# A change to a kernel

A Trainium2 kernel in raw Bass. Each change is traced through the code before it is run; then its result is given, and at the end why.

## The inputs

From the reference program:

~~~python
kernel_name = 'mk_metaformer_d1_conv_nchw384_r2_8828d5'
~~~

The reference program's inputs, by name, type and shape:

~~~text
x: float32 [1, 192, 128, 128]
L0_conv_spatial_interaction: float32 [1, 1, 128, 128]
L0_conv_ln_w: float32 [192]
L0_conv_ln_b: float32 [192]
L0_conv_w_qkv: float32 [576, 192]
L0_conv_w_dw: float32 [576, 1, 3, 3]
L0_conv_w_proj: float32 [192, 192]
L0_conv_temperature: float32 [8, 1, 1]
L0_ffn_gate_w: float32 [192, 4]
L0_ffn_gate_b: float32 [4]
L0_ffn_w1: float32 [4, 192, 768]
L0_ffn_b1: float32 [4, 768]
L0_ffn_w2: float32 [4, 768, 192]
L0_ffn_b2: float32 [4, 192]
~~~

## The kernel

This version passes the check below. Parts that the changes do not touch are left out, as marked.

~~~python
import concourse.bass as bass
from concourse import mybir
from contextlib import ExitStack
FP32 = mybir.dt.float32
F32R = mybir.dt.float32r
ALU = mybir.AluOpType
ACT = mybir.ActivationFunctionType
AX = mybir.AxisListType.X
C = 192
H = W = 128
ROWS = 4
TOK = ROWS * W
NB = H // ROWS
CA = 128
CB = C - CA
# ... lines 16 to 18 left out
E = 4
HID = 4 * C
CH = HID // 128
NCH = E * CH
LAG = 2
ZT = [(0, 128), (128, 128), (256, 128), (384, G2), (480, G2)]
QK = 3
KX = 3
PE_TAPS = [0, 1, 2]
# ... lines 28 to 31 left out
class Step:
# ... lines 33 to 50 left out
    def within(self, lo, hi):
        return not self.static or lo <= self.val <= hi
def wait(eng, sem, value):
    if isinstance(value, int) and value <= 0:
        return
    eng.wait_ge(sem, value)
# ... lines 57 to 65 left out
def build(nc, x, spat, ln_w, ln_b, w_qkv, w_dw, w_proj, temperature, gate_w, gate_b, w1, b1, w2, b2, out):
    top = ExitStack()
    with top:
        def sb(stack, name, shape, dt=FP32):
            return stack.enter_context(nc.sbuf_tensor(name, shape, dt))
        def sem(name):
            return top.enter_context(nc.semaphore(name))
# ... lines 73 to 78 left out
        ident = sb(top, "ident", [128, 128])
        w1_ah = sb(top, "w1_ah", [CA, NCH * 128], F32R)
        w1_al = sb(top, "w1_al", [CA, NCH * 128], F32R)
        w1_ch = sb(top, "w1_ch", [128, NCH * 128], F32R)
# ... lines 83 to 91 stand in the diff
        mt = sb(top, "mt", [G2, 2, C])
        xh_a = sb(top, "xh_a", [CA, 2, TOK], F32R)
        xl_a = sb(top, "xl_a", [CA, 2, TOK], F32R)
        x_c = sb(top, "x_c", [128, 2, TOK], F32R)
        tn = sb(top, "tn", [128, ROWS, 2 * 128])
        xtok = sb(top, "xtok", [128, 2, ROWS, C])
        stat = sb(top, "stat", [128, 2, ROWS, 6])
        mv = sb(top, "mv", [128, 2, ROWS, 2])
# ... lines 100 to 105 left out
        with p1:
# ... lines 107 to 146 left out
            ld_w = sem("ld_w")
            ld_zero = sem("ld_zero")
            ld_x = [sem("ld_x0"), sem("ld_x1")]
            ld_s = [sem("ld_s0"), sem("ld_s1")]
            st_xt = [sem("st_xt0"), sem("st_xt1")]
            st_v = sem("st_v")
            ld_e = sem("ld_e")
            e_hi, e_lo = sem("e_hi"), sem("e_lo")
            const = sem("const")
            su_v, su_t, su_a = sem("su_v"), sem("su_t"), sem("su_a")
            xt_t, xt_a = sem("xt_t"), sem("xt_a")
            stats = sem("stats")
            r_link, r_ok = sem("r_link"), sem("r_ok")
            tn_ok, tn_dup = sem("tn_ok"), sem("tn_dup")
            ac_t = sem("ac_t")
            hi_ok, lo_ok = sem("hi_ok"), sem("lo_ok")
            z_t, z_a = sem("z_t"), sem("z_a")
            carry = sem("carry")
            dw_t, dw_l = sem("dw_t"), [sem(f"dw_l{ct}") for ct in range(QK)]
            qs_ok, sq_ok = sem("qs_ok"), sem("sq_ok")
            q_t, q_a, gr_t = sem("q_t"), sem("q_a"), sem("gr_t")
            row_z = sem("row_z")
            at_v, at_t, at_a, at_p = sem("at_v"), sem("at_t"), sem("at_a"), sem("at_p")
            FIRST, LAST, LO, HI = -2, NB + 2, 3, NB - 6
            def slots(n):
                if n.static and n.val == 0:
                    return 1, ROWS
                if n.static and n.val == NB:
                    return 0, 1
# ... lines 176 to 182 stand in the diff
                    if b.within(0, NB - 1):
                        wait(sp, xt_t, b.val - 1)
                        cols = bass.ds(b.val * TOK, TOK)
                        sp.dma_start(xc_a[:, b.par, :], x_view[0:CA, cols]).then_inc(ld_x[b.par], 16)
                        sp.dma_start(xc_b[:, b.par, :], x_view[CA:C, cols]).then_inc(ld_x[b.par], 16)
                n_w = [0]
                def load_w(dst, src):
                    n_w[0] += 1
                    sp.dma_start(dst, src).then_inc(ld_w, 16)
                load_x(Step(0, 0))
                for ct, (o, m) in enumerate(ZT):
                    load_w(wn[0:m, ct, :], w_qkv[o:o + m, :])
                load_w(lnw_bb[:, :], ln_w.rearrange("(a c) -> a c", a=1).to_broadcast([128, C]))
                load_w(lnb_bb[:, :], ln_b.rearrange("(a c) -> a c", a=1).to_broadcast([128, C]))
                dw_rows = w_dw.rearrange("o a y x -> o (a y x)")
                load_w(wdw[:, :, :], dw_rows[0:QK * 128, :].rearrange("(t p) k -> p t k", p=128))
                load_w(wdw_v[:, :, :], dw_rows[2 * C:3 * C, :].rearrange("(t p) k -> p t k", p=G2))
# ... lines 200 to 218 stand in the diff
                w2_rows = w2.rearrange("e (m p) d -> p (e m) d", p=128)
                def stage_piece(n):
                    wait(sp, e_lo, n)
                    if n == 0:
                        dst = stage[:, :].rearrange("p (e h) -> p e h", e=E)
                        sp.dma_start(dst, w1_rows[0:CA]).then_inc(ld_e, 32)
                    elif n == 1:
                        for o in (0, CB):
                            dst = stage[o:o + CB, :].rearrange("p (e h) -> p e h", e=E)
                            sp.dma_start(dst, w1_rows[CA:C]).then_inc(ld_e, 16)
                    else:
                        k = NCH // 2
                        dst = stage[:, 0:k * C].rearrange("p (m d) -> p m d", d=C)
                        sp.dma_start(dst, w2_rows[:, (n - 2) * k:(n - 1) * k, :]).then_inc(ld_e, 32)
                def step(i):
                    load_x(i + 4)
                    b = i + 2
                    if b.within(0, NB - 1):
                        sp.wait_ge(xt_a, 2 * b.val + 2)
# ... lines 238 to 240 left out
                    if n.within(0, NB):
                        wait(sp, qs_ok, QK * (n.val - 1))
# ... lines 243 to 247 left out
                    if i.within(0, NB - 1):
                        sp.wait_ge(z_a, 5 * i.val + 5)
# ... lines 250 to 253 left out
                steps(sp, step, FIRST, LAST, LO, HI)
                for n in range(1, 4):
                    stage_piece(n)
                sp.wait_ge(ld_zero, 32)
                for p in (0, 1):
                    sp.wait_ge(st_xt[p], 16 * NB // 2)
# ... lines 260 to 266 stand in the diff
                nc.gpsimd.memset(zwin[1][:, :, :, :], 0.0).then_inc(const, 1)
# ... lines 268 to 284 stand in the diff
                def step(i):
                    n = i - 1
                    if n.within(0, NB):
# ... lines 288 to 291 left out
                        for ct in range(QK):
                            pool.wait_ge(dw_l[ct], n_dve * (n.val + 1))
                            nc.gpsimd.tensor_tensor(qs[:, n.par, ct, lo:hi, :], acc[:, ct, lo:hi, :],
                                                    s_bc[:, n.par, lo:hi, :], ALU.mult).then_inc(qs_ok, 1)
                    b = i + 2
                    if b.within(0, NB - 1):
# ... lines 298 to 300 left out
                        base = links * b.val
                        def link(k, ins):
                            ins.then_inc(r_link, 1)
                            pool.wait_ge(r_link, base + k)
# ... lines 305 to 313 left out
                        nc.gpsimd.tensor_tensor(rstd[:, b.par, :], t[2], t[1], ALU.mult).then_inc(r_ok, 1)
# ... lines 315 to 322 left out
                nc.gpsimd.tensor_scalar(n2[:, 1, :], pw[:, 0, 0:QK], -1.0, 0.0, ALU.mult, ALU.add).then_inc(at_p, 1)
                pool.wait_ge(at_p, 1)
                nc.gpsimd.tensor_tensor(n2[:, 2, :], n2[:, 0, :], n2[:, 1, :], ALU.pow).then_inc(at_p, 1)
# ... lines 326 to 334 stand in the diff
                    nc.scalar.activation(wq_ch[:, o:o + m], zb[ct % 2][:, 128:128 + m], ACT.Copy).then_inc(su_a, 1)
                act.wait_ge(su_t, 11)
                nc.scalar.activation(s_tok[:, :], db[0][:, 0:128], ACT.Copy).then_inc(su_a, 1)
# ... lines 338 to 344 stand in the diff
                        c = ROWS * n.val - 1 + t
                        act.wait_ge(q_t, c + 1)
                        wait(act, gr_t, c - 1)
                        nc.scalar.activation(qk_tok[:, t % 2, :], qb[:, 0:2 * C], ACT.Copy).then_inc(q_a, 1)
# ... lines 349 to 363 left out
                def step(i):
                    if i.within(0, NB - 1):
                        act.wait_ge(ac_t, 2 * i.val + 1)
                        wait(act, z_t, 5 * i.val)
                        nc.scalar.activation(xh_a[:, 0, :], tp[0][:, :], ACT.Copy).then_inc(hi_ok, 1)
                        act.wait_ge(ac_t, 2 * i.val + 2)
                        nc.scalar.activation(x_c[:, 0, :], tp[1][:, :], ACT.Copy).then_inc(hi_ok, 1)
# ... lines 371 to 411 left out
                for n in range(4):
# ... lines 413 to 418 left out
                    nc.scalar.activation(dst, src, ACT.Copy).then_inc(e_hi, 1)
                act.wait_ge(at_t, 1)
                nc.scalar.activation(rn_row[:, :], db[0][0:QK, 0:128], ACT.Copy).then_inc(at_a, 1)
                act.wait_ge(at_t, 2)
                nc.scalar.activation(rb[:, :], db[1][0:G2, 0:2 * C], ACT.Copy).then_inc(at_a, 1)
                act.wait_ge(at_v, 12)
                for g in (0, 1):
                    nc.scalar.activation(attn[:, 2, g, :], attn[:, 1, g, :], ACT.Exp, bias=acol[:, 2, g:g + 1],
                                         accum_out=acol[:, 3, g:g + 1]).then_inc(at_a, 1)
# ... lines 428 to 431 left out
            def _(dve):
                dve.wait_ge(ld_w, 16 * N_LD_W)
                n_v = [0]
                def link(ins):
                    n_v[0] += 1
                    ins.then_inc(su_v, 1)
                    dve.wait_ge(su_v, n_v[0])
                for ct, (o, m) in enumerate(ZT):
                    nc.vector.tensor_tensor(wp[0:m, ct, 0:C], wn[0:m, ct, :], lnw_bb[0:m, :], ALU.mult)
# ... lines 441 to 455 stand in the diff
                    if n.within(0, NB - 1):
                        dve.wait_ge(z_a, 5 * n.val + QK)
                    wait(dve, carry, n.val)
                    if n.static and n.val == NB:
                        dve.wait_ge(row_z, 1)
                def tap(n, ct, k):
# ... lines 462 to 471 left out
                    nc.vector.scalar_tensor_tensor(
                        out=a, in0=zwin[n.par][:, ct, ky + lo:ky + hi, kx:kx + W],
                        scalar=wdw[:, ct, DVE_TAPS[k]:DVE_TAPS[k] + 1], in1=before, op0=ALU.mult, op1=ALU.add).then_inc(dw_l[ct], 1)
                def step(i):
                    if i.within(0, NB - 1):
                        dve.wait_ge(hi_ok, 2 * i.val + 1)
                        nc.vector.tensor_tensor(xl_a[:, 0, :], tp[0][:, :], xh_a[:, 0, :].bitcast(FP32), ALU.subtract).then_inc(lo_ok, 1)
# ... lines 479 to 510 left out
                    if b.within(0, NB - 1):
                        dve.wait_ge(su_v, n_v[0] + b.val + 1)
# ... lines 513 to 521 left out
                for n in range(4):
# ... lines 523 to 528 left out
                    nc.vector.tensor_tensor(dst, src, hi.bitcast(FP32), ALU.subtract).then_inc(e_lo, 1)
# ... lines 530 to 536 left out
                for g in (0, 1):
                    nc.vector.tensor_tensor(attn[:, 0, g, :], rb[:, G2 * g:G2 * g + G2], ident[0:G2, 0:G2], ALU.mult).then_inc(at_v, 1)
                dve.wait_ge(at_v, 5)
                nc.vector.reduce_sum(acol[:, 0, :], attn[:, 0, :, :], AX).then_inc(at_v, 1)
                dve.wait_ge(at_v, 6)
# ... lines 542 to 548 stand in the diff
                dve.wait_ge(at_v, 9)
                nc.vector.tensor_tensor(attn[:, 1, :, :].rearrange("p g c -> p (g c)"), attn[:, 0, :, :].rearrange("p g c -> p (g c)"),
                                        mask[:, :, :, :].rearrange("p g h c -> p (g h c)"), ALU.add).then_inc(at_v, 1)
# ... lines 552 to 554 left out
                nc.vector.tensor_scalar(acol[:, 2, :], acol[:, 4, :], -1.0, None, ALU.mult).then_inc(at_v, 1)
                dve.wait_ge(at_a, 4)
                nc.vector.reciprocal(acol[:, 5, :], acol[:, 3, :]).then_inc(at_v, 1)
                dve.wait_ge(at_v, 13)
                for g in (0, 1):
# ... lines 560 to 570 stand in the diff
                for g in (0, 1):
# ... lines 572 to 580 stand in the diff
                        if n.within(0, NB - 1):
                            pe.wait_ge(z_a, 5 * n.val + QK)
                        wait(pe, carry, n.val)
# ... lines 584 to 618 left out
                def z(i, ct):
# ... lines 620 to 625 left out
                    ops = [(wq_ah, xh_a), (wq_al, xh_a), (wq_ah, xl_a), (wq_ch, x_c), (wq_cl, x_c)]
# ... lines 627 to 629 left out
                def step(i):
# ... lines 631 to 674 left out
                    if i.within(0, NB - 1):
                        for ct in range(1, 5):
                            z(i, ct)
                steps(pe, step, FIRST, LAST, LO, HI)
# ... lines 679 to 685 stand in the diff
                pe.wait_ge(at_v, 15)
                for g in (0, 1):
                    last = nc.tensor.matmul(db[0][0:G2, g * C:g * C + C], attn[:, 3, g, :], wpt[:, g, :], start=True, stop=True)
                last.then_inc(at_t, 1)
        p2 = ExitStack()
        with p2:
            vwin = sb(p2, "vwin", [G2, 2, 2, 6, W + 2])
            vd = sb(p2, "vd", [G2, 2, ROWS, W])
            y_acc = sb(p2, "y_acc", [128, 2, ROWS, 2 * C])
            hf = sb(p2, "hf", [128, 3, TOK])
            hh = sb(p2, "hh", [128, 3, TOK], F32R)
            hl = sb(p2, "hl", [128, 3, TOK], F32R)
            fin = sb(p2, "fin", [128, ROWS, C])
            fin_a = sb(p2, "fin_a", [CA, TOK])
            fin_b = sb(p2, "fin_b", [CB, TOK])
            sc = sb(p2, "sc", [128, 8, ROWS, E])
            cmp_ = sb(p2, "cmp", [128, 4, ROWS, E, E])
            col = sb(p2, "col", [128, 6, ROWS])
# ... lines 704 to 711 stand in the diff
            c2 = sem("c2")
            ld_xt = [sem("ld_xt0"), sem("ld_xt1")]
            ld_v = [sem("ld_v0"), sem("ld_v1")]
            st_out = sem("st_out")
# ... lines 716 to 731 stand in the diff
                done = (E * s.val + e) * (CH - 1 + ROWS) + m + 1
                return done + (ROWS - 1 if t is None else t) if m == CH - 1 else done
            def buffer_free(eng, i, k):
                old = (i, k - 3) if k >= 3 else (i - 1, k - 3 + NCH)
                if old[0].within(0, NB - 1):
                    eng.wait_ge(y_t, second_done(*old))
            blk = p2.enter_context(nc.Block())
            @blk.sync
            def _(sp):
                def load(b):
                    if not b.within(0, NB - 1):
                        return
                    wait(sp, x1_ok, ROWS * (b.val - 1))
                    sp.dma_start(xtok[:, b.par, :, :], xtok_dram[bass.ds(b.val * ROWS, ROWS), :, :].rearrange("r p c -> p r c"))\
                        .then_inc(ld_xt[b.par], 16)
# ... lines 747 to 760 stand in the diff
                sp.wait_ge(st_out, 32 * NB)
            @blk.gpsimd
            def _(pool):
# ... lines 764 to 780 stand in the diff
                        pool.wait_ge(r2_l, b.val + 1)
                        nc.gpsimd.tensor_tensor(rstd[:, 0, :], small[:, 4, :], pw[:, 0, :], ALU.pow).then_inc(r2_ok, 1)
                        pool.wait_ge(g_v, GATE_V * b.val + 3)
                        nc.gpsimd.tensor_tensor(sc[:, 2, :, :], e_base[:, :, :], sc[:, 1, :, :], ALU.pow).then_inc(g_p, 1)
                steps(pool, step, FIRST2, LAST2, LO2, HI2)
            @blk.scalar
            def _(act):
                def chunk(i, k):
# ... lines 789 to 794 left out
                    nc.scalar.activation(hh[:, k % 3, :], hf[:, k % 3, :], ACT.Copy).then_inc(hh_ok, 1)
                def step(i):
                    cur, nxt, old = i.within(0, NB - 1), (i + 1).within(0, NB - 1), (i - 1).within(0, NB - 1)
# ... lines 798 to 826 stand in the diff
                            wait(act, l1, NCH * (b.val - 1))
                            nc.scalar.activation(xh_a[:, b.par, :], mb[0][:, :], ACT.Copy).then_inc(hi2, 1)
                            act.wait_ge(ac2, 2 * b.val + 2)
                            nc.scalar.activation(x_c[:, b.par, :], mb[1][:, :], ACT.Copy).then_inc(hi2, 1)
                steps(act, step, FIRST2, LAST2, LO2, HI2)
            @blk.vector
            def _(dve):
                def tap(b, n):
# ... lines 835 to 840 left out
                    if k == 0:
                        ins = nc.vector.tensor_scalar(vd[:, g, :, :], src, wdw_v[:, g, 0:1], None, ALU.mult)
                    else:
                        dve.wait_ge(vd_l, 18 * b.val + n)
                        ins = nc.vector.scalar_tensor_tensor(out=vd[:, g, :, :], in0=src, scalar=wdw_v[:, g, k:k + 1],
                                                             in1=vd[:, g, :, :], op0=ALU.mult, op1=ALU.add)
                    ins.then_inc(vd_l, 1)
                def expert_sum(s, e):
# ... lines 849 to 855 stand in the diff
                    for t in range(ROWS):
# ... lines 857 to 866 stand in the diff
                    dve.wait_ge(g_v, base + 2)
                    wait(dve, gm_ok, b.val)
                    nc.vector.tensor_tensor(sc[:, 1, :, :], sc[:, 0, :, :], col[:, 0, :, None].to_broadcast([128, ROWS, E]),
                                            ALU.subtract).then_inc(g_v, 1)
                def gate_2(b):
                    p = sc[:, 2, :, :]
                    other = p[:, :, None, :].to_broadcast([128, ROWS, E, E])
                    own = p[:, :, :, None].to_broadcast([128, ROWS, E, E])
                    dve.wait_ge(g_p, b.val + 1)
                    nc.vector.tensor_tensor(cmp_[:, 0], other, own, ALU.is_gt).then_inc(g_l, 1)
                    nc.vector.tensor_tensor(cmp_[:, 1], other, own, ALU.is_equal).then_inc(g_l, 1)
                    nc.vector.reduce_sum(col[:, 1, :], p, AX).then_inc(g_l, 1)
                    yield
                    dve.wait_ge(g_l, GATE_L * b.val + 2)
                    nc.vector.tensor_tensor(cmp_[:, 2], cmp_[:, 1], tri[:, :, :, :], ALU.mult).then_inc(g_l, 1)
                    yield
                    dve.wait_ge(g_l, GATE_L * b.val + 4)
                    nc.vector.tensor_tensor(cmp_[:, 3], cmp_[:, 2], cmp_[:, 0], ALU.add).then_inc(g_l, 1)
                    yield
                    dve.wait_ge(g_l, GATE_L * b.val + 5)
                    nc.vector.reduce_sum(sc[:, 3, :, :], cmp_[:, 3], AX).then_inc(g_l, 1)
                    yield
                    dve.wait_ge(g_l, GATE_L * b.val + 6)
                    nc.vector.scalar_tensor_tensor(out=sc[:, 4, :, :], in0=sc[:, 3, :, :], scalar=1.5, in1=p,
                                                   op0=ALU.is_lt, op1=ALU.mult).then_inc(g_l, 1)
                    yield
                    dve.wait_ge(g_l, GATE_L * b.val + 7)
                    nc.vector.reduce_sum(col[:, 2, :], sc[:, 4, :, :], AX).then_inc(g_l, 1)
                    yield
                    dve.wait_ge(g_l, GATE_L * b.val + 8)
                    nc.vector.scalar_tensor_tensor(out=col[:, 3, :], in0=col[:, 1, :], scalar=EPS_GATE, in1=col[:, 2, :],
                                                   op0=ALU.mult, op1=ALU.add).then_inc(g_l, 1)
                    yield
                    dve.wait_ge(g_l, GATE_L * b.val + 9)
                    nc.vector.reciprocal(col[:, 4, :], col[:, 3, :]).then_inc(g_l, 1)
# ... lines 902 to 913 stand in the diff
                        if m == 0 and e > 0 and cur:
                            expert_sum(i, e - 1)
                        if k == LAG - 1 and old:
                            expert_sum(i - 1, E - 1)
                        if cur:
                            c = NCH * i.val + k
# ... lines 920 to 926 left out
                        if nxt:
# ... lines 928 to 930 left out
                            if k == X1_AT:
                                dve.wait_ge(ld_xt[b.par], 16 * b.half + 16)
                                wait(dve, fin_ok, b.val - 1)
                                for t in range(ROWS):
                                    dve.wait_ge(co_t, 2 * b.val + t // 2 + 1)
                                    nc.vector.scalar_tensor_tensor(
                                        out=y_acc[:, b.par, t, 0:C], in0=mb[t // 2][:, t % 2 * C:t % 2 * C + C],
                                        scalar=s_tok[:, bass.ds(b.val * ROWS + t, 1)], in1=xtok[:, b.par, t, :],
                                        op0=ALU.mult, op1=ALU.add).then_inc(x1_ok, 1)
# ... lines 940 to 948 left out
                            if k == TN_AT:
                                dve.wait_ge(r2_ok, b.val + 1)
                                wait(dve, ac2, 2 * b.val)
                                for t in range(ROWS):
# ... lines 953 to 958 stand in the diff
                                nc.vector.tensor_tensor(x_c[CB:128, b.par, :], mb[1][CB:128, :], x_c[CB:128, b.par, :].bitcast(FP32), ALU.subtract)\
# ... lines 960 to 966 stand in the diff
                def first(i, k):
                    c = NCH * i.val + k
                    if k == 0:
                        pe.wait_ge(lo2, 2 * i.val + 2)
                    wait(pe, gelu, c - 1)
                    ops = [(w1_ah, xh_a), (w1_al, xh_a), (w1_ah, xl_a), (w1_ch, x_c), (w1_cl, x_c)]
                    for n, (w, v) in enumerate(ops):
                        last = nc.tensor.matmul(lb[k % 2][:, :], w[:, k * 128:k * 128 + 128], v[:, i.par, :], start=(n == 0), stop=(n == 4))
                    last.then_inc(l1, 1)
                def second(s, k):
                    c = NCH * s.val + k
                    e, m = divmod(k, CH)
                    ex = E * s.val + e
                    pe.wait_ge(hl_ok, c + 1)
                    for t in range(ROWS):
                        if m == 0:
                            wait(pe, y_v, 4 * (ex - 1) + t + 1)
                        cols = slice(t * 128, t * 128 + 128)
                        nc.tensor.matmul(yb[t][:, 0:2 * C], hh[:, k % 3, cols], w2_hl[:, k, :], start=(m == 0), stop=False, skip_group_check=True)
                        last = nc.tensor.matmul(yb[t][:, 0:C], hl[:, k % 3, cols], w2_hl[:, k, 0:C], start=False, stop=(m == CH - 1), skip_group_check=True)
                        if t == ROWS - 1 or m == CH - 1:
                            last.then_inc(y_t, 1)
                def step(i):
                    cur, nxt, old = i.within(0, NB - 1), (i + 1).within(0, NB - 1), (i - 1).within(0, NB - 1)
# ... lines 991 to 1036 stand in the diff
                            for h in (0, 1):
                                pe.wait_ge((tn2, tn2_dup)[h], b.val + 1)
# ... lines 1039 to 1058 stand in the diff
        "L0_conv_w_proj", "L0_conv_temperature", "L0_ffn_gate_w", "L0_ffn_gate_b", "L0_ffn_w1", "L0_ffn_b1",
        "L0_ffn_w2", "L0_ffn_b2"]
def kernel(**inputs):
# ... lines 1062 to 1075 left out
~~~

## The check

Each version is built for the chip and then run in the instruction-level simulator with its race detector on. The run must end, and the outputs must be finite and agree with the reference within bounds. A version can fail by a data race, a semaphore race, a deadlock, NaN or inf, wrong values, a read of memory that it has not written, or a refusal by the build. The simulator fills memory that was never written with NaN and refuses most reads of bytes that still belong to an earlier tile.

## Change 1, to the kernel above

~~~diff
--- before.py
+++ after.py
@@ -83,9 +83,6 @@
         w1_cl = sb(top, "w1_cl", [128, NCH * 128], F32R)
         w2_hl = sb(top, "w2_hl", [128, NCH, 2 * C], F32R)
         b1_col = sb(top, "b1_col", [128, NCH])
-        b2_row = sb(top, "b2_row", [E, C])
-        gate_raw = sb(top, "gate_raw", [128, 2, E])
-        gate_r = sb(top, "gate_r", [128, 4, 128], F32R)
         gate_bb = sb(top, "gate_bb", [128, E])
         wdw_v = sb(top, "wdw_v", [G2, 2, 9])
         s_tok = sb(top, "s_tok", [128, H])
@@ -176,7 +173,7 @@
                 return 0, ROWS
             n_dve = len(DVE_TAPS)
             blk = p1.enter_context(nc.Block())
-            N_LD_W = 26
+            N_LD_W = 22
             @blk.sync
             def _(sp):
                 def load_x(b):
@@ -200,19 +197,15 @@
                 load_w(s_rows[:, :], s_view)
                 load_w(wpr[:, 0, :], w_proj[0:CA, :])
                 load_w(wpr[0:CB, 1, :], w_proj[CA:C, :])
-                load_w(gate_raw[:, 0, :], gate_w[0:CA, :])
-                load_w(gate_raw[0:CB, 1, :], gate_w[CA:C, :])
-                load_w(gate_raw[CB:128, 1, :], gate_w[CA:C, :])
                 load_w(gate_bb[:, :], gate_b.rearrange("(a c) -> a c", a=1).to_broadcast([128, E]))
                 for h in range(HEADS):
                     load_w(temp[HD * (h % 4):HD * (h % 4) + HD, h // 4:h // 4 + 1],
                            temperature[h:h + 1, :, 0].to_broadcast([HD, 1]))
-                load_w(b2_row[:, :], b2)
                 with nc.allow_non_contiguous_dma(reason="24 columns of biases, once"):
                     load_w(b1_col[:, :], b1.rearrange("e (m p) -> p (e m)", p=128))
                 assert n_w[0] == N_LD_W, n_w
                 load_x(Step(0, 1))
-                sp.wait_ge(const, 8)
+                sp.wait_ge(const, 7)
                 sp.dma_start(v_view[:, :, 0, :], zero[:, 0, :, :]).then_inc(ld_zero, 16)
                 sp.dma_start(v_view[:, :, H + 1, :], zero[:, 1, :, :]).then_inc(ld_zero, 16)
                 w1_rows = w1.rearrange("e c h -> c e h")
@@ -260,7 +253,6 @@
                 sp.wait_ge(st_v, 16 * NB)
             @blk.gpsimd
             def _(pool):
-                nc.gpsimd.memset(gate_r[:, :, :].bitcast(FP32), 0.0).then_inc(const, 1)
                 nc.gpsimd.memset(ident[:, :], 0.0).then_inc(const, 1)
                 nc.gpsimd.memset(zero[:, :, :, :], 0.0).then_inc(const, 1)
                 nc.gpsimd.memset(zwin[0][:, :, :, :], 0.0).then_inc(const, 1)
@@ -268,17 +260,17 @@
                 nc.gpsimd.memset(pw[:, 0, :], -0.5).then_inc(const, 1)
                 nc.gpsimd.memset(pw[:, 1, :], EPS_C).then_inc(const, 1)
                 nc.gpsimd.memset(pw[:, 2, :], EPS_LN).then_inc(const, 1)
-                pool.wait_ge(const, 8)
+                pool.wait_ge(const, 7)
                 nc.gpsimd.affine_select(out=ident[:, :], in_=ident[:, :], compare_op=ALU.not_equal, fill=1.0,
                                         base=0, pattern=[[-1, 128]], channel_multiplier=1).then_inc(const, 1)
                 nc.gpsimd.memset(sel[:, :, :], 0.0).then_inc(const, 1)
                 nc.gpsimd.memset(mask[:, :, :, :], 0.0).then_inc(const, 1)
-                pool.wait_ge(const, 11)
+                pool.wait_ge(const, 10)
                 nc.gpsimd.affine_select(out=sel[:, :, :], in_=sel[:, :, :], compare_op=ALU.not_equal, fill=1.0,
                                         base=0, pattern=[[-1, QK], [0, G2]], channel_multiplier=1).then_inc(const, 1)
                 nc.gpsimd.affine_select(out=mask[:, :, :, :], in_=mask[:, :, :, :], compare_op=ALU.is_ge, fill=NEG,
                                         base=0, pattern=[[0, 2], [-HD, E], [0, HD]], channel_multiplier=1).then_inc(const, 1)
-                pool.wait_ge(const, 13)
+                pool.wait_ge(const, 12)
                 nc.gpsimd.affine_select(out=mask[:, :, :, :], in_=mask[:, :, :, :], compare_op=ALU.is_ge, fill=NEG,
                                         base=HD - 1, pattern=[[0, 2], [HD, E], [0, HD]], channel_multiplier=-1).then_inc(const, 1)
                 links = 5
@@ -326,9 +318,6 @@
             @blk.scalar
             def _(act):
                 act.wait_ge(ld_w, 16 * N_LD_W)
-                act.wait_ge(const, 1)
-                nc.scalar.activation(gate_r[:, 0, 0:E], gate_raw[:, 0, :], ACT.Copy).then_inc(su_a, 1)
-                nc.scalar.activation(gate_r[:, 2, 0:E], gate_raw[:, 1, :], ACT.Copy).then_inc(su_a, 1)
                 for ct, (o, m) in enumerate(ZT):
                     act.wait_ge(su_t, 2 * ct + 2)
                     nc.scalar.activation(wq_ah[:, o:o + m], zb[ct % 2][:, 0:m], ACT.Copy).then_inc(su_a, 1)
@@ -338,7 +327,7 @@
                 act.wait_ge(su_t, 12)
                 nc.scalar.activation(wpt[:, :, :], db[1][0:G2, 0:2 * C].rearrange("p (g o) -> p g o", g=2), ACT.Copy)\
                     .then_inc(su_a, 1)
-                act.wait_ge(const, 8)
+                act.wait_ge(const, 7)
                 def copy_q(n, t):
                     lo, hi = slots(n)
                     if lo <= t < hi:
@@ -441,15 +430,12 @@
                     nc.vector.tensor_tensor(wp[0:m, ct, C:256], wn[0:m, ct, CA:C], lnw_bb[0:m, CA:C], ALU.mult)
                     link(nc.vector.tensor_tensor(wtmp[0:m, :], wn[0:m, ct, :], lnb_bb[0:m, :], ALU.mult))
                     link(nc.vector.reduce_sum(bz[0:m, ct:ct + 1], wtmp[0:m, :], AX))
-                dve.wait_ge(su_a, 2)
-                link(nc.vector.tensor_tensor(gate_r[:, 1, 0:E], gate_raw[:, 0, :], gate_r[:, 0, 0:E].bitcast(FP32), ALU.subtract))
-                link(nc.vector.tensor_tensor(gate_r[:, 3, 0:E], gate_raw[:, 1, :], gate_r[:, 2, 0:E].bitcast(FP32), ALU.subtract))
-                dve.wait_ge(const, 9)
+                dve.wait_ge(const, 8)
                 for ct in range(QK):
                     for k, tap in enumerate(PE_TAPS):
                         link(nc.vector.tensor_scalar(diag[:, ct, k, :], ident[:, :], wdw[:, ct, tap:tap + 1], None, ALU.mult))
                 for ct, (o, m) in enumerate(ZT):
-                    dve.wait_ge(su_a, 2 * ct + 4)
+                    dve.wait_ge(su_a, 2 * ct + 2)
                     link(nc.vector.tensor_tensor(wq_al[:, o:o + m], zb[ct % 2][:, 0:m], wq_ah[:, o:o + m].bitcast(FP32), ALU.subtract))
                     link(nc.vector.tensor_tensor(wq_cl[:, o:o + m], zb[ct % 2][:, 128:128 + m], wq_ch[:, o:o + m].bitcast(FP32), ALU.subtract))
                 def window_ready(n):
@@ -542,7 +528,7 @@
                 nc.vector.tensor_tensor(acol[:, 1, :], acol[:, 0, :], temp[:, :], ALU.mult).then_inc(at_v, 1)
                 dve.wait_ge(at_v, 7)
                 dve.wait_ge(gr_t, H)
-                dve.wait_ge(const, 14)
+                dve.wait_ge(const, 13)
                 for g in (0, 1):
                     nc.vector.scalar_tensor_tensor(out=attn[:, 0, g, :], in0=gb[0:G2, G2 * g:G2 * g + G2], scalar=acol[:, 1, g:g + 1],
                                                    in1=rb[:, C + G2 * g:C + G2 * g + G2], op0=ALU.mult, op1=ALU.mult).then_inc(at_v, 1)
@@ -560,11 +546,11 @@
                     nc.vector.tensor_scalar(attn[:, 3, g, :], attn[:, 2, g, :], acol[:, 5, g:g + 1], None, ALU.mult).then_inc(at_v, 1)
             @blk.tensor
             def _(pe):
-                pe.wait_ge(const, 9)
+                pe.wait_ge(const, 8)
                 for ct, (o, m) in enumerate(ZT):
                     pe.wait_ge(su_v, 2 * ct + 2)
                     if ct >= 2:
-                        pe.wait_ge(su_v, 10 + 2 + QK * len(PE_TAPS) + 2 * (ct - 1))
+                        pe.wait_ge(su_v, 10 + QK * len(PE_TAPS) + 2 * (ct - 1))
                     nc.tensor.transpose(zb[ct % 2][:, 0:m], wp[0:m, ct, 0:CA], ident[0:m, 0:m]).then_inc(su_t, 1)
                     nc.tensor.transpose(zb[ct % 2][:, 128:128 + m], wp[0:m, ct, CA:256], ident[0:m, 0:m]).then_inc(su_t, 1)
                 nc.tensor.transpose(db[0][:, 0:128], s_rows[:, :], ident[:, :]).then_inc(su_t, 1)
@@ -572,9 +558,9 @@
                     nc.tensor.transpose(db[1][0:G2, g * C:g * C + CA], wpr[:, 0, G2 * g:G2 * g + G2], ident[:, :])
                     last = nc.tensor.transpose(db[1][0:G2, g * C + CA:g * C + C], wpr[0:CB, 1, G2 * g:G2 * g + G2], ident[0:CB, 0:CB])
                 last.then_inc(su_t, 1)
-                n_su_v = 10 + 2 + QK * len(PE_TAPS) + 10
+                n_su_v = 10 + QK * len(PE_TAPS) + 10
                 pe.wait_ge(su_v, n_su_v)
-                pe.wait_ge(su_a, 14)
+                pe.wait_ge(su_a, 12)
                 def dw(n, ct):
                     lo, hi = slots(n)
                     if ct == 0:
@@ -679,7 +665,7 @@
                 pe.wait_ge(at_v, 3)
                 nc.tensor.transpose(db[0][0:QK, 0:128], n2[:, 1, :], ident[:, :]).then_inc(at_t, 1)
                 pe.wait_ge(at_a, 1)
-                pe.wait_ge(const, 13)
+                pe.wait_ge(const, 12)
                 for ct in range(QK):
                     last = nc.tensor.matmul(db[1][0:G2, ct * 128:ct * 128 + 128], sel[:, ct, :], rn_row[:, :], start=True, stop=True)
                 last.then_inc(at_t, 1)
@@ -704,8 +690,14 @@
             tri = sb(p2, "tri", [128, ROWS, E, E])
             e_base = sb(p2, "e_base", [128, ROWS, E])
             gm = sb(p2, "gm", [128, 2, ROWS, E])
-            gmt = sb(p2, "gmt", [E, TOK])
-            sc_row = sb(p2, "sc_row", [E, TOK])
+            gate_bc = sb(p2, "gate_bc", [128, C, E])
+            b2_bc = sb(p2, "b2_bc", [128, E, C])
+            score = sb(p2, "score", [128, ROWS, E])
+            prods = sb(p2, "prods", [128, 4, C])
+            b2_p = sb(p2, "b2_p", [128, E, C])
+            b2_q = sb(p2, "b2_q", [128, 2, C])
+            zcol = sb(p2, "zcol", [128, 1])
+            b2_s = sb(p2, "b2_s", [128, ROWS, C])
             lb = banks[0:2]
             yb = banks[2:6]
             mb = banks[6:8]
@@ -716,16 +708,17 @@
             vd_l, vd_ok = sem("vd_l"), sem("vd_ok")
             co_t = sem("co_t")
             x1_ok, bn_l, mv2, r2_l, r2_ok, tn2, tn2_dup, ac2 = (sem(s) for s in ("x1_ok", "bn_l", "mv2", "r2_l", "r2_ok", "tn2", "tn2_dup", "ac2"))
-            hi2, lo2, g_t, g_a, g_v, g_p, g_l, gm_ok = (sem(s) for s in ("hi2", "lo2", "g_t", "g_a", "g_v", "g_p", "g_l", "gm_ok"))
-            gt_t, gt_a, b2_t, b2_a = (sem(s) for s in ("gt_t", "gt_a", "b2_t", "b2_a"))
+            hi2, lo2, sc_l, g_v, g_p, g_l, gm_ok = (sem(s) for s in ("hi2", "lo2", "sc_l", "g_v", "g_p", "g_l", "gm_ok"))
+            ld_g, b2_l, ylo_ok, fin_l = (sem(s) for s in ("ld_g", "b2_l", "ylo_ok", "fin_l"))
             l1, gelu, hh_ok, hl_ok, y_t, y_v = (sem(s) for s in ("l1", "gelu", "hh_ok", "hl_ok", "y_t", "y_v"))
             fin_ok, ot_t, ot_a = sem("fin_ok"), sem("ot_t"), sem("ot_a")
-            FIRST2, LAST2, LO2, HI2 = -1, NB, 1, NB - 4
-            GATE_AT = {2: 4, 3: 5}
-            TAPS_AT = {0: 1, 3: 1, 4: 2, 5: 2, 6: 1, 8: 1, 9: 2, 10: 2, 11: 2, 12: 1, 14: 2, 15: 1}
+            FIRST2, LAST2, LO2, HI2 = -1, NB + 1, 2, NB - 3
+            GATE_AT = {3: 4, 4: 5}
+            TAPS_AT = {0: 2, 2: 2, 3: 2, 4: 1, 5: 2, 6: 1, 8: 2, 9: 2, 10: 2, 11: 2}
             assert sum(TAPS_AT.values()) == 18
-            PROJ_AT, X1_AT, TN_AT, AC_AT, HI_AT, LO_AT, SCORE_AT, SCORE_TR_AT, GATE1_AT = 16, 16, 18, 19, 19, 20, 21, 22, 23
-            GT_AT, B2_AT, B2C_AT, OUT_AT, OUTC_AT = 4, 5, 6, 8, 9
+            PROJ_AT, X1_AT, TN_AT, TN_DUP_AT, AC_AT, HI_AT, LO_AT, GATE1_AT = 14, 15, 17, 18, 20, 20, 21, 22
+            SCORE_AT = {18: 4, 19: 4, 20: 4, 21: 4}
+            OUT_AT, OUTC_AT, PROJ0_AT = 2, 2, 8
             GATE_V, GATE_L = 3, 10
             def second_done(s, k, t=None):
                 e, m = divmod(k, CH)
@@ -747,14 +740,18 @@
                     for g in (0, 1):
                         sp.dma_start(vwin[:, b.par, g, :, 1:W + 1], v_view[:, g, bass.ds(b.val * ROWS, 6), :]).then_inc(ld_v[b.par], 16)
                 def step(i):
-                    load(i + 2)
-                    b = i - 1
+                    b = i - 2
                     if b.within(0, NB - 1):
                         cols = bass.ds(b.val * TOK, TOK)
                         sp.wait_ge(ot_a, 2 * b.val + 1)
                         sp.dma_start(out_view[0:CA, cols], fin_a[:, :]).then_inc(st_out, 16)
                         sp.wait_ge(ot_a, 2 * b.val + 2)
                         sp.dma_start(out_view[CA:C, cols], fin_b[:, :]).then_inc(st_out, 16)
+                    load(i + 2)
+                sp.dma_start(gate_bc[:, :, :].rearrange("p c e -> p (c e)"),
+                             gate_w.rearrange("c e -> (c e)").rearrange("(a n) -> a n", a=1).to_broadcast([128, C * E])).then_inc(ld_g, 16)
+                sp.dma_start(b2_bc[:, :, :].rearrange("p e c -> p (e c)"),
+                             b2.rearrange("e c -> (e c)").rearrange("(a n) -> a n", a=1).to_broadcast([128, E * C])).then_inc(ld_g, 16)
                 sp.wait_ge(c2, 1)
                 load(Step(0, 0))
                 steps(sp, step, FIRST2, LAST2, LO2, HI2)
@@ -764,17 +761,36 @@
                 nc.gpsimd.memset(vwin[:, :, :, :, :], 0.0).then_inc(c2, 1)
                 nc.gpsimd.memset(tri[:, :, :, :], 1.0).then_inc(c2, 1)
                 nc.gpsimd.memset(e_base[:, :, :], E_BASE).then_inc(c2, 1)
-                pool.wait_ge(c2, 3)
+                nc.gpsimd.memset(zcol[:, :], 0.0).then_inc(c2, 1)
+                pool.wait_ge(c2, 4)
                 nc.gpsimd.affine_select(out=tri[:, :, :, :], in_=tri[:, :, :, :], compare_op=ALU.is_gt, fill=0.0,
                                         base=0, pattern=[[0, ROWS], [1, E], [-1, E]], channel_multiplier=0).then_inc(c2, 1)
+                pool.wait_ge(ld_g, 32)
                 def step(i):
                     b = i - 1
                     if b.within(0, NB - 1):
                         pool.wait_ge(y_v, 4 * E * b.val + 4 * E)
                         wait(pool, ot_t, 2 * b.val)
                         nc.gpsimd.tensor_tensor(fin[:, :, :], y_acc[:, b.par, :, 0:C], y_acc[:, b.par, :, C:2 * C], ALU.add)\
-                            .then_inc(fin_ok, 1)
+                            .then_inc(fin_l, 1)
+                        pool.wait_ge(fin_l, b.val + 1)
+                        nc.gpsimd.tensor_tensor(fin[:, :, :], fin[:, :, :], b2_s[:, :, :], ALU.add).then_inc(fin_ok, 1)
+                        pool.wait_ge(fin_ok, b.val + 1)
                     b = i + 1
+                    if b.within(0, NB - 1):
+                        zeros = zcol[:, :, None].to_broadcast([128, ROWS, C])
+                        nc.gpsimd.tensor_tensor(y_acc[:, b.par, :, C:2 * C], zeros, zeros, ALU.add).then_inc(ylo_ok, 1)
+                    if i.within(0, NB - 1):
+                        pool.wait_ge(gm_ok, i.val + 1)
+                        for t in range(ROWS):
+                            base = 3 * (ROWS * i.val + t)
+                            nc.gpsimd.tensor_tensor(b2_p[:, :, :], b2_bc[:, :, :], gm[:, i.par, t, :, None].to_broadcast([128, E, C]),
+                                                    ALU.mult).then_inc(b2_l, 1)
+                            pool.wait_ge(b2_l, base + 1)
+                            nc.gpsimd.tensor_tensor(b2_q[:, :, :], b2_p[:, 0:2, :], b2_p[:, 2:4, :], ALU.add).then_inc(b2_l, 1)
+                            pool.wait_ge(b2_l, base + 2)
+                            nc.gpsimd.tensor_tensor(b2_s[:, t, :], b2_q[:, 0, :], b2_q[:, 1, :], ALU.add).then_inc(b2_l, 1)
+                            pool.wait_ge(b2_l, base + 3)
                     if b.within(0, NB - 1):
                         pool.wait_ge(mv2, b.val + 1)
                         nc.gpsimd.tensor_tensor(small[:, 4, :], mv[:, 0, :, 1], pw[:, 2, :], ALU.add).then_inc(r2_l, 1)
@@ -798,29 +814,16 @@
                     for k in range(NCH):
                         if cur:
                             chunk(i, k)
-                        if k == GT_AT and cur:
-                            act.wait_ge(gt_t, i.val + 1)
-                            wait(act, b2_t, 2 * i.val)
-                            nc.scalar.activation(gmt[:, :], mb[0][0:E, :], ACT.Copy).then_inc(gt_a, 1)
-                        if k == B2C_AT and cur:
-                            for h in (0, 1):
-                                act.wait_ge(b2_t, 2 * i.val + h + 1)
-                                wait(act, fin_ok, i.val - 1)
-                                nc.scalar.activation(y_acc[:, i.par, 2 * h:2 * h + 2, C:2 * C],
-                                                     mb[h][:, 0:2 * C].rearrange("p (t c) -> p t c", c=C), ACT.Copy).then_inc(b2_a, 1)
-                        if k == OUTC_AT and old:
-                            b = i - 1
+                        b = i - 2
+                        if k == OUTC_AT and b.within(0, NB - 1):
                             act.wait_ge(ot_t, 2 * b.val + 1)
                             wait(act, st_out, 32 * b.val)
                             nc.scalar.activation(fin_a[:, :], mb[0][:, :], ACT.Copy).then_inc(ot_a, 1)
                             act.wait_ge(ot_t, 2 * b.val + 2)
                             nc.scalar.activation(fin_b[:, :], mb[1][0:CB, :], ACT.Copy).then_inc(ot_a, 1)
-                        if k == TN_AT and nxt:
+                        if k == TN_DUP_AT and nxt:
                             act.wait_ge(tn2, i.val + 2)
                             nc.scalar.activation(tn[:, :, C:256], tn[:, :, CA:C], ACT.Copy).then_inc(tn2_dup, 1)
-                        if k == SCORE_AT and nxt:
-                            act.wait_ge(g_t, 2 * (i + 1).val + 1)
-                            nc.scalar.activation(sc_row[:, :], mb[0][0:E, :], ACT.Copy).then_inc(g_a, 1)
                         if k == HI_AT and nxt:
                             b = i + 1
                             act.wait_ge(ac2, 2 * b.val + 1)
@@ -849,7 +852,7 @@
                     ex = E * s.val + e
                     if e == 0:
                         dve.wait_ge(gm_ok, s.val + 1)
-                        dve.wait_ge(b2_a, 2 * s.val + 2)
+                        dve.wait_ge(ylo_ok, s.val + 1)
                         dve.wait_ge(x1_ok, ROWS * s.val + ROWS)
                     else:
                         dve.wait_ge(y_v, 4 * ex)
@@ -857,10 +860,17 @@
                         dve.wait_ge(y_t, second_done(s, CH * e + CH - 1, t))
                         nc.vector.scalar_tensor_tensor(out=y_acc[:, s.par, t, :], in0=yb[t][:, 0:2 * C], scalar=gm[:, s.par, t, e:e + 1],
                                                        in1=y_acc[:, s.par, t, :], op0=ALU.mult, op1=ALU.add).then_inc(y_v, 1)
+                def score_part(b, n):
+                    t, e = divmod(n, E)
+                    if n == 0:
+                        dve.wait_ge(tn2, b.val + 1)
+                    wait(dve, sc_l, ROWS * E * b.val + n - 3)
+                    nc.vector.scalar_tensor_tensor(out=prods[:, n % 4, :], in0=tn[:, t, 0:C], scalar=1.0, in1=gate_bc[:, :, e],
+                                                   op0=ALU.mult, op1=ALU.mult, accum_out=score[:, t, e:e + 1]).then_inc(sc_l, 1)
                 def gate_1(b):
                     base = GATE_V * b.val
-                    dve.wait_ge(g_t, 2 * b.val + 2)
-                    nc.vector.tensor_tensor(sc[:, 0, :, :], mb[1][:, 0:ROWS * E].rearrange("p (t e) -> p t e", e=E),
+                    dve.wait_ge(sc_l, ROWS * E * (b.val + 1))
+                    nc.vector.tensor_tensor(sc[:, 0, :, :], score[:, :, :],
                                             gate_bb[:, None, :].to_broadcast([128, ROWS, E]), ALU.add).then_inc(g_v, 1)
                     dve.wait_ge(g_v, base + 1)
                     nc.vector.tensor_reduce(out=col[:, 0, :], in_=sc[:, 0, :, :], axis=AX, op=ALU.max).then_inc(g_v, 1)
@@ -902,12 +912,13 @@
                     yield
                     dve.wait_ge(g_l, GATE_L * b.val + 10)
                     wait(dve, y_v, 4 * E * (b.val - 1))
+                    wait(dve, fin_ok, b.val - 1)
                     nc.vector.tensor_tensor(gm[:, b.par, :, :], sc[:, 4, :, :], col[:, 4, :, None].to_broadcast([128, ROWS, E]),
                                             ALU.mult).then_inc(gm_ok, 1)
                     yield
                 def step(i):
                     cur, nxt, old = i.within(0, NB - 1), (i + 1).within(0, NB - 1), (i - 1).within(0, NB - 1)
-                    taps = 0
+                    taps = scored = 0
                     gate = gate_2(i)
                     for k in range(NCH):
                         e, m = divmod(k + 1 - LAG, CH)
@@ -953,6 +964,9 @@
                                     last = nc.vector.tensor_scalar(tn[:, t, 0:C], y_acc[:, b.par, t, 0:C], mv[:, 0, t, 0:1],
                                                                    rstd[:, 0, t:t + 1], ALU.subtract, ALU.mult)
                                 last.then_inc(tn2, 1)
+                            for _ in range(SCORE_AT.get(k, 0)):
+                                score_part(b, scored)
+                                scored += 1
                             if k == LO_AT:
                                 dve.wait_ge(hi2, 2 * b.val + 2)
                                 nc.vector.tensor_tensor(xl_a[:, b.par, :], mb[0][:, :], xh_a[:, b.par, :].bitcast(FP32), ALU.subtract).then_inc(lo2, 1)
@@ -960,7 +974,8 @@
                                     .then_inc(lo2, 1)
                             if k == GATE1_AT:
                                 gate_1(b)
-                dve.wait_ge(c2, 4)
+                dve.wait_ge(c2, 5)
+                dve.wait_ge(ld_g, 32)
                 steps(dve, step, FIRST2, LAST2, LO2, HI2)
             @blk.tensor
             def _(pe):
@@ -991,46 +1006,24 @@
                     for k in range(NCH):
                         if cur:
                             first(i, k)
-                        if k < LAG:
-                            if old:
-                                second(i - 1, NCH - LAG + k)
-                        elif cur:
-                            second(i, k - LAG)
-                        if cur and k == GT_AT:
-                            pe.wait_ge(gm_ok, i.val + 1)
-                            for t in range(ROWS):
-                                last = nc.tensor.transpose(mb[0][0:E, t * 128:t * 128 + 128], gm[:, i.par, t, :], ident[:, :])
-                            last.then_inc(gt_t, 1)
-                        if cur and k == B2_AT:
-                            pe.wait_ge(gt_a, i.val + 1)
-                            for t in range(ROWS):
-                                last = nc.tensor.matmul(mb[t // 2][:, t % 2 * C:t % 2 * C + C], gmt[:, t * 128:t * 128 + 128], b2_row[:, :],
-                                                        start=True, stop=True)
-                                if t % 2:
-                                    last.then_inc(b2_t, 1)
-                        if old and k == OUT_AT:
-                            b = i - 1
+                        b = i - 2
+                        if k == OUT_AT and b.within(0, NB - 1):
                             pe.wait_ge(fin_ok, b.val + 1)
-                            if cur:
-                                pe.wait_ge(b2_a, 2 * i.val + 2)
                             for t in range(ROWS):
                                 last = nc.tensor.transpose(mb[0][:, t * 128:t * 128 + 128], fin[:, t, 0:CA], ident[:, :])
                             last.then_inc(ot_t, 1)
                             for t in range(ROWS):
                                 last = nc.tensor.transpose(mb[1][0:CB, t * 128:t * 128 + 128], fin[:, t, CA:C], ident[:, :])
                             last.then_inc(ot_t, 1)
-                        if nxt and k == PROJ_AT:
-                            b = i + 1
-                            pe.wait_ge(vd_l, 18 * b.val + 18)
-                            if old:
-                                pe.wait_ge(ot_a, 2 * (i - 1).val + 2)
-                            elif cur:
-                                pe.wait_ge(b2_a, 2 * i.val + 2)
+                        if nxt and k in (PROJ0_AT, PROJ_AT):
+                            b, g = i + 1, int(k == PROJ_AT)
+                            pe.wait_ge(vd_l, 18 * b.val + 9 * g + 9)
+                            if (i - 2).within(0, NB - 1):
+                                pe.wait_ge(ot_a, 2 * (i - 2).val + 2)
                             for t in range(ROWS):
-                                for g in (0, 1):
-                                    last = nc.tensor.matmul(mb[t // 2][:, t % 2 * C:t % 2 * C + C], vd[:, g, t, :], mt[:, g, :],
-                                                            start=(g == 0), stop=(g == 1))
-                                if t % 2:
+                                last = nc.tensor.matmul(mb[t // 2][:, t % 2 * C:t % 2 * C + C], vd[:, g, t, :], mt[:, g, :],
+                                                        start=(g == 0 and t % 2 == 0), stop=(g == 1), skip_group_check=True)
+                                if g == 1 and t % 2:
                                     last.then_inc(co_t, 1)
                         if nxt and k == AC_AT:
                             b = i + 1
@@ -1039,20 +1032,11 @@
                                 for t in range(ROWS):
                                     last = nc.tensor.transpose(mb[h][:, t * 128:t * 128 + 128], tn[:, t, h * 128:h * 128 + 128], ident[:, :])
                                 last.then_inc(ac2, 1)
-                        if nxt and k == SCORE_AT:
-                            b = i + 1
-                            pe.wait_ge(lo2, 2 * b.val + 2)
-                            ops = [(xh_a, 0), (xh_a, 1), (xl_a, 0), (x_c, 2), (x_c, 3)]
-                            for n, (v, w) in enumerate(ops):
-                                last = nc.tensor.matmul(mb[0][:, :], gate_r[:, w, :], v[:, b.par, :], start=(n == 0), stop=(n == 4))
-                            last.then_inc(g_t, 1)
-                        if nxt and k == SCORE_TR_AT:
-                            b = i + 1
-                            pe.wait_ge(g_a, b.val + 1)
-                            for t in range(ROWS):
-                                last = nc.tensor.matmul(mb[1][:, t * E:t * E + E], sc_row[:, t * 128:t * 128 + 128], ident[0:E, 0:E],
-                                                        start=True, stop=True)
-                            last.then_inc(g_t, 1)
+                        if k < LAG:
+                            if old:
+                                second(i - 1, NCH - LAG + k)
+                        elif cur:
+                            second(i, k - LAG)
                 steps(pe, step, FIRST2, LAST2, LO2, HI2)
     return nc
 _INS = ["x", "L0_conv_spatial_interaction", "L0_conv_ln_w", "L0_conv_ln_b", "L0_conv_w_qkv", "L0_conv_w_dw",
~~~

### Trace

1. Hunks in diff order.
 - Top buffers: `b2_row`, `gate_raw`, `gate_r` go.
 - Phase 1 SP: `N_LD_W` 26 to 22, four loads gone, `const` wait 8 to 7.
 - Pool: one memset gone, `const` waits 7, 10, 12.
 - ACT: two `su_a` copies gone. DVE: two `su_v` links gone, waits shifted. PE: `su_v`, `su_a`, `const` counts shifted.
 - Phase 2 buffers: `gate_bc`, `b2_bc`, `score`, `prods`, `b2_p`, `b2_q`, `zcol`, `b2_s` in; `gmt`, `sc_row` out.
 - Semaphores `sc_l`, `ld_g`, `b2_l`, `ylo_ok`, `fin_l` in; schedule constants altered; `LAST2` is NB+1.
 - SP stores block i-2 and loads `ld_g`. Pool sums b2, zeroes the low half of `y_acc`, and adds b2 into `fin`.
 - ACT and PE: output at i-2, k=2; projection split over k=8 and k=14 in `mb`.
 - DVE: scores through `accum_out`, `gm` waits also on `fin_ok`.

2. Phase 1 counts. Loads: three `gate_raw` plus one `b2_row` removed, 26-4=22. Initial memsets: ident, zero, zwin0, zwin1, three pw = 7. Ident select makes 8, sel and mask memsets 10, two selects 12, the last 13. Waits 7, 8, 10, 12, 13 match. `su_a`: 5*2 + 2 = 12. `su_v`: 10 + 9 + 10, with the ct offset 10+9+2(ct-1). All agree. ACT's dropped `const >= 1` guarded only `gate_r`.

3. Space. The new phase 2 buffers cost 3072*5+1536+64+4 less 4096, with 2848 bytes freed in the top buffers, so growth is about 10 KB. The printed buffers alive in phase 2 (four w1 tables 49152, `w2_hl` 36864, the rest) come to about 185 KB of decimal bytes against about 208 KiB. The unprinted ones are few; no pressure is shown.

4. Who writes the new buffers? `gate_bc` and `b2_bc` are loaded with `ld_g`, total 32; Pool and DVE wait for 32. `zcol` is a memset before `c2 >= 4`. `b2_s[:, t]` is written at Pool step i after `gm_ok >= i+1`, and read at step i+1 by the `fin` add, with `b2_l` base+3 waited between. Block 0: written at i=0, read at i=1. Rewriting at i=1 follows `pool.wait_ge(fin_ok, b.val + 1)`. Pool touches only SBUF. Closed.

5. `y_acc` low half: Pool zeroes block i+1 at step i, after finishing block i-1 of the same parity and waiting `fin_ok`. DVE's first expert sum waits `ylo_ok >= s+1`. `gm` of parity b is rewritten after `fin_ok >= b-1`, so block b-2's b2 reads are over.

6. Scores: calls n=0..15, four each at k=18..21. `sc_l >= 16b+n-3` means part n-4, the last user of `prods[n%4]`, is complete. `gate_1` at k=22 waits 16(b+1). `tn` is ready by `tn2`. ACT's duplicate at k=18 writes columns 192..255 while scores read 0..191: disjoint.

7. Projection split. Does `start` clear a half-finished sum? In bank mb[0], t=0, g=0 starts and clears the bits; t=1, g=0 has no start and overwrites columns 192..383, whose bits are clear. At k=14, g=1 has no start and adds. The Trainium skill's PSUM page gives exactly this behaviour for groups in disjoint columns. Between k=8 and k=14 no PE line writes mb. Taps by k=5 number 2+2+2+1+2=9, and 18 by k=11. The tap's g index is in left-out lines; the waits 18b+9 and 18b+18 suit nine per g.

8. Deadlock around output. PE at step i, k=2 needs `fin_ok >= i-1`, from Pool step i-1. That needs `y_v` of block i-2 (DVE step i-1, k=1) and `ot_t` of block i-3 (PE step i-1, k=2). ACT's chunk order and SP's store-before-load order only look backwards. No cycle appears.

9. mb reuse by output in the steady state. At a middle i=10, `first(10, 0)` waits `lo2 >= 22`, so the readers of block 10's transposes are done before OUT(8). Then PROJ0 at k=8 waits `ot_a >= 2*8+2 = 18`, so ACT has drained both banks. Closed.

10. The last trips, NB=32. At i=31 `nxt` is false, so no projection and no `ot_a` wait follows OUT(29). At i=32, OUT(30) writes mb again. Is ACT's copy of 29 over? `first(31, 23)` waits `gelu >= 24*31+22`, whose chunks stand behind the k=2 copies on ACT's FIFO queue. That orders this pair.

11. At i=32 `cur` is false. PE runs `second(31, 22)`, `second(31, 23)` and then OUT(30), with `ot_t` reaching 62. At i=33 only OUT(31) remains. Its sole wait is `pe.wait_ge(fin_ok, b.val + 1)`, that is 32, before `nc.tensor.transpose(mb[0]...)`. Does `fin_ok = 32` imply that ACT finished `nc.scalar.activation(fin_a[:, :], mb[0][:, :], ...)` for block 30?

12. Chain behind it: Pool step 32 waits `y_v >= 512` (DVE, from `y_t`) and `wait(pool, ot_t, 62)` (PE's own transposes), then its own `fin_l`. None comes from ACT's `ot_a`. `ot_a` is waited on by SP and by the projection branch, which needs `nxt`. ACT's block 30 copies wait `ot_t >= 61`, `st_out >= 960` and `ot_t >= 62`; the second is a store's completion that PE never sees. At i=32 ACT has no chunk, so the gelu path of step 10 is absent. The last gelu value PE or DVE consumed belongs to chunks before the copies.

13. So ACT's reads of mb[0] and mb[1] for block 30 and PE's writes of block 31 into the same banks have no order between them. ACT can sit behind the DMA store of block 29 while Pool finishes and PE proceeds. Earlier, with output at i-1, OUT(30) came in a step with chunks after it, and those ordered it; the delay to i-2 removed that tail cover. The Trainium skill's PSUM page also makes a same-bank access by two engines at once a collision.

14. Neighbours: `fin` is overwritten by Pool only after `ot_t`, and `fin_a` after `st_out`; both hold. The loop range 2..NB-3 keeps i-2 at 0 or above and i+2 at most 31.

15. Weighing: counts, space, accumulation and waits in the steady state close. The one fault is at the end, in the mb banks between ACT's copies for block 30 and PE's transposes for block 31. It is unordered on every schedule, so the race detector is expected to report it.

Verdict before the run: it fails with a data race (chance of passing: 7 in 100).

### Result

The version failed with a data race.

~~~text
PsumBankConflict: PSUM bank conflict (core 0): PE WRITE(bank6) and the earlier Activation READ(bank6) both use PSUM bank 6, partitions 0-31, and nothing orders them: the earlier instruction is Activation instruction #2293 and engine PE is only synchronized with Activation instructions through #2292.
Prior Instruction I-5074 : ACT Activation wait:S[st_out]>=960 out=[dt.float32@fin_a_set:[[512, 128], [1, 512]]] in=[dt.float32@bank6_set:[[512, 128], [1, 512]], 0, 1, 0] func=ActivationFunctionType.Copy  update:S[ot_a]++1
Current Instruction I-9750 :  PE Matmult wait:S[fin_ok]>=32 out=[dt.float32@bank6_set:[[512, 128], [1, 128]]] in=[dt.float32@ident_set:[[128, 128], [1, 128]], dt.float32@fin_set:[[768, 128], [1, 128]]] start_tensor_calc=True stop_tensor_calc=True is_transpose=True tile_size=(128, 128) tile_position=(0, 0) 
~~~

## Trying a fix

Steps 11 to 13 found this fault: bank6 is mb[0], Activation I-5074 with st_out>=960 is the fin_a copy of block 30, and PE I-9750 with fin_ok>=32 opens block 31's output. A repair must make PE wait for ot_a of the preceding block before either bank is rewritten.

~~~diff
--- before.py
+++ after.py
@@ -1010,4 +1010,5 @@
                         if k == OUT_AT and b.within(0, NB - 1):
                             pe.wait_ge(fin_ok, b.val + 1)
+                            wait(pe, ot_a, 2 * b.val)
                             for t in range(ROWS):
                                 last = nc.tensor.transpose(mb[0][:, t * 128:t * 128 + 128], fin[:, t, 0:CA], ident[:, :])
~~~

ACT raises ot_a twice per block, so 2 * b.val is reached once block b-1's fin_a and fin_b copies are both done; for block 31 that is 62. The copies need only earlier transposes and earlier stores, so no wait cycle arises. Block 0 waits for nothing. The remaining risk is a second fault that this one hid, in the b2 or score path or beside a left-out line; the printed counts there close. Chance of passing: 88 in 100.

The patched version passed the check.

The pass confirms that `wait(pe, ot_a, 2 * b.val)` orders the banks in the simulator; the patched version was not run on a chip. It cures the fault. Up to block 29 the previous step's projection already demanded the same count, so the new wait adds no order there. The first try's "must make PE wait for ot_a" is too strong: Pool could wait for it before raising `fin_ok`.

## Why change 1 failed

The rule comes from the check's message: two engines that use one PSUM bank on the same partitions need an order between them. Before the change, block 30's output stood at `k == OUT_AT` of step 31, where later chunks and their `gelu` waits ordered ACT's copies before block 31's transposes.

The output on a chip could be wrong. The Trainium skill's PSUM page says that a same-bank overlap raises `PSUM_COLLISION` and mostly gives colliding readers wrong data, and a late ACT could copy block 31 as block 30. Pool's adds may often hide it.

The trace in hindsight. The forecast of a data race was right, and the deciding steps 11 to 13 hold. Bank 7 is not in the message; the same reasoning makes it likely. Step 8's deadlock question and step 3's space are settled by the patched version, which built and ran to the end. Step 7 rested on left-out tap lines, step 10 on the left-out `gelu` increment in `chunk`, and step 3 on unprinted buffers. The pass found no fault in them, but it does not test step 10's path alone, since the new wait also covers block 29's copies.

To carry over. When a stage that reuses a PSUM bank is moved to another step, check in the last trips too that each write is still ordered after the previous read, by the reader's own semaphore or by a chain of other waits, since waits under a guard such as `nxt` and waits borrowed from other work can vanish there.
